# A change to a kernel

A Trainium2 kernel in Tile for eight cores. Each change is traced through the code before it is run; then its result is given, and at the end why.

## The inputs

From the reference program:

~~~python
kernel_name = 'mk_xattn_ffn_d1_seqx_r4_3f722a'
~~~

The reference program's inputs, by name, type and shape, before any split over the cores:

~~~text
x: bfloat16 [4, 512, 256]
ctx_1024: bfloat16 [4, 512, 256]
L0_xattn_igate_kernel: bfloat16 [768, 8]
L0_xattn_igate_bias: bfloat16 [8]
L0_xattn_fgate_kernel: bfloat16 [768, 8]
L0_xattn_fgate_bias: bfloat16 [8]
L0_ffn_w_router: bfloat16 [256, 32]
L0_ffn_w_gate: bfloat16 [32, 256, 256]
L0_ffn_w_up: bfloat16 [32, 256, 256]
L0_ffn_w_down: bfloat16 [32, 256, 256]
~~~

## The kernel

This version passes the check below.

~~~python
import ml_dtypes
import numpy as np
from concourse import mybir
import concourse.bass as bass
dt = mybir.dt
AF = mybir.ActivationFunctionType
OP = mybir.AluOpType
AX = mybir.AxisListType
F32, BF, U32, F16 = dt.float32, dt.bfloat16, dt.uint32, dt.float16
GROUPS = [list(range(8))]
ALL = ("core_a", "core_b", "hbm")
NEG = -1.0e30
SQE = float(np.sqrt(32.0e-6))
LQS = float(np.log(1.0 / 32.0 ** 0.5))
def _const_a():
    j, i = np.arange(128)[:, None], np.arange(128)[None, :]
    c = np.zeros((128, 400), np.float32)
    c[:, 0:128] = j == i
    c[:, 128:256] = -(j <= i).astype(np.float32)
    c[:, 256:384] = np.where(j <= i, 0.0, -30000.0)
    for h in range(8):
        c[[64 + h, 96 + h], 384 + h] = 1.0
        c[[64 + h, 96 + h], 392 + h] = -1.0
    return c.astype(ml_dtypes.bfloat16)
def _const_b():
    blk = np.zeros((128, 8, 64), np.float32)
    e = np.zeros((128, 2, 4, 32), np.float32)
    for h in range(8):
        blk[[h, 32 + h], h] = 1.0
        blk[[64 + h, 96 + h], h] = -1.0
        e[[64 + h, 96 + h], h % 2, h // 2] = 1.0
    return np.concatenate([blk.reshape(128, 512), e.reshape(128, 256), -e.reshape(128, 256)], 1).astype(ml_dtypes.bfloat16)
def _const_c():
    j, i = np.arange(128)[:, None], np.arange(128)[None, :]
    u = (j < i).astype(np.float32)
    ui = (j <= i).astype(np.float32)
    e = np.arange(32)
    row = lambda v: np.broadcast_to(np.asarray(v, np.float32).reshape(1, -1), (128, np.size(v)))
    tab = ((e >> 1) & 1) * 1280 + (e >> 2) * 160 + (e & 1) * 80
    reset = np.tile([0.0] + [1.0] * 7, 4)
    before = (np.arange(3)[None, :] < (np.arange(8) // 2)[:, None]).astype(np.float32)
    return np.concatenate([u - 1, ui - 1, u, ui, u, u, row(e), row(tab), row(np.arange(4) * 80 + 1), row(reset), row(before)], 1).astype(ml_dtypes.bfloat16)
def input_shard_spec():
    return {
        "x": (("core_a", "core_b"), None, None),
        "ctx_1024": (("core_a", "core_b"), None, None),
        "L0_ffn_w_gate": (ALL, None, None),
        "L0_ffn_w_up": (ALL, None, None),
        "L0_ffn_w_down": (ALL, None, None),
    }
def kernel(tc, ins, outs):
    nc = tc.nc
    V, S, T, P = nc.vector, nc.scalar, nc.tensor, nc.gpsimd
    x, ctx = ins["x"], ins["ctx_1024"]
    out = outs[0]
    pid = nc.partition_id()
    own = bass.ds(pid % 2, 1)
    with (
        tc.sbuf_pool(name="sb", bufs=1) as sb,
        tc.psum_pool(name="ps", bufs=2) as ps,
        tc.tile_pool(name="dr", bufs=1, space=bass.MemoryType.DRAM) as dr,
    ):
        def t(shape, dtype, name):
            return sb.tile(shape, dtype, name=name)
        def pt(shape, dtype, name, tag):
            return ps.tile(shape, dtype, name=name, tag=tag)
        dc = nc.inline_tensor(_const_c(), name="const_c")
        da = nc.inline_tensor(_const_a(), name="const_a")
        db = nc.inline_tensor(_const_b(), name="const_b")
        xin = t([128, 4, 256], BF, "xin")
        xsrc = x[0].rearrange("(n p) d -> p n d", p=128)
        nc.sync.dma_start(out=xin[:, 0:2], in_=xsrc[:, 0:2])
        nc.scalar.dma_start(out=xin[:, 2:4], in_=xsrc[:, 2:4])
        cin = t([128, 4, 256], BF, "cin")
        nc.sync.dma_start(out=cin[:], in_=ctx[0].rearrange("(n p) d -> p n d", p=128))
        S.preload_act_table_set("natural_log_exp_and_others")
        ca = t([128, 400], BF, "ca")
        nc.sync.dma_start(out=ca[:], in_=da[:, :])
        wi = t([128, 6, 8], BF, "wi")
        nc.sync.dma_start(out=wi[:], in_=ins["L0_xattn_igate_kernel"].rearrange("(k p) h -> p k h", p=128))
        wf = t([128, 6, 8], BF, "wf")
        nc.scalar.dma_start(out=wf[:], in_=ins["L0_xattn_fgate_kernel"].rearrange("(k p) h -> p k h", p=128))
        bias = t([1, 2, 8], BF, "bias")
        nc.sync.dma_start(out=bias[:, 0, :], in_=ins["L0_xattn_igate_bias"][None, :])
        nc.scalar.dma_start(out=bias[:, 1, :], in_=ins["L0_xattn_fgate_bias"][None, :])
        cb = t([128, 1024], BF, "cb")
        nc.sync.dma_start(out=cb[:], in_=db[:, :])
        RB = t([128, 4, 512], BF, "RB")
        nc.sync.dma_start(out=RB[0:64], in_=db[0:64, 0:512].unsqueeze(1).broadcast_to([64, 4, 512]))
        xo = t([128, 2, 256], BF, "xo")
        nc.sync.dma_start(out=xo[:], in_=x[0].rearrange("(a p c) d -> p a c d", a=2, c=2)[:, :, own, :].rearrange("p a c d -> p (a c) d"))
        wr = t([128, 2, 33], BF, "wr")
        P.memset(wr[:, :, 32:33], 1.0)
        nc.sync.dma_start(out=wr[:, :, 0:32], in_=ins["L0_ffn_w_router"].rearrange("(k p) e -> p k e", p=128))
        NC = 6 * 128 + 32 + 32 + 4 + 32 + 24
        cc_ = t([128, NC], BF, "cc_")
        nc.sync.dma_start(out=cc_[:], in_=dc[:, :])
        wg = t([128, 4, 2, 256], BF, "wg")
        nc.sync.dma_start(out=wg[:], in_=ins["L0_ffn_w_gate"].rearrange("e (k p) f -> p e k f", p=128))
        wu = t([128, 4, 2, 256], BF, "wu")
        nc.sync.dma_start(out=wu[:], in_=ins["L0_ffn_w_up"].rearrange("e (k p) f -> p e k f", p=128))
        wd = t([128, 4, 2, 256], BF, "wd")
        nc.sync.dma_start(out=wd[:], in_=ins["L0_ffn_w_down"].rearrange("e (k p) f -> p e k f", p=128))
        idb, nub, maskf, sel, nsel = ca[:, 0:128], ca[:, 128:256], ca[:, 256:384], ca[:, 384:392], ca[:, 392:400]
        blk = cb[:, 0:512]
        ehp = cb[:, 512:768].rearrange("p (r c) -> p r c", r=2)
        ehn = cb[:, 768:1024].rearrange("p (r c) -> p r c", r=2)
        onesb = t([128, 128], BF, "onesb")
        V.memset(onesb[:], 1.0)
        negb = t([128, 128], BF, "negb")
        V.memset(negb[:], -1.0)
        c_eps5 = t([128, 1], F32, "c_eps5")
        V.memset(c_eps5[:], 1e-5)
        c_eps6 = t([128, 1], F32, "c_eps6")
        V.memset(c_eps6[:], 1e-6)
        c_d = t([128, 1], F32, "c_d")
        V.memset(c_d[:], SQE * 1e-6)
        c_q = t([128, 1], F32, "c_q")
        V.memset(c_q[:], LQS)
        alh = t([128, 2, 4, 128], BF, "alh")
        V.memset(alh[:], 0.0)
        qbd = t([128, 4, 4, 2, 64], BF, "qbd")
        P.memset(qbd[:], 0.0)
        zf = t([128, 128], F32, "zf")
        P.memset(zf[:], 0.0)
        asp = t([128, 512], BF, "asp")
        P.memset(asp[64:128, :], 1.0)
        mS = t([128, 4, 33], BF, "mS")
        V.memset(mS[:], 0.0)
        for g in range(4):
            V.memset(mS[32 * g:32 * g + 32, g, :], 1.0)
        va = t([128, 4, 8, 33], BF, "va")
        P.memset(va[:, :, :, 32:33], 1.0)
        P.tensor_copy(va[:, :, :, 0:32], cin[:].rearrange("p n (h d) -> p n h d", h=8))
        W = t([128, 6, 2, 8], BF, "W")
        P.tensor_copy(W[:, :, 0, :].rearrange("p k (g r) -> p k g r", g=4), wi[:].rearrange("p k (r g) -> p k g r", g=4))
        P.tensor_copy(W[:, :, 1, :].rearrange("p k (g r) -> p k g r", g=4), wf[:].rearrange("p k (r g) -> p k g r", g=4))
        bp = t([1, 2, 8], BF, "bp")
        P.tensor_copy(bp[:].rearrange("p a (g r) -> p a g r", g=4), bias[:].rearrange("p a (r g) -> p a g r", g=4))
        tab_e = cc_[:, 768:800]
        tab_row = cc_[:, 800:832]
        tab4 = cc_[:, 832:836]
        reset = cc_[:, 836:868]
        before = cc_[:, 868:892].rearrange("p (k b) -> p k b", k=8)
        ub1, ui1 = cc_[:, 0:128], cc_[:, 128:256]
        stack = cc_[:, 256:768].rearrange("p (s c i) -> p s c i", s=2, c=2)
        msch = tc.manual_schedule(engines={mybir.EngineType.PE, mybir.EngineType.Activation, mybir.EngineType.DVE})
        msch.__enter__()
        st = t([128, 4, 6], F32, "st")
        mv = t([128, 4, 2], F32, "mv")
        rs = t([128, 4], F32, "rs")
        qn = t([128, 4, 256], BF, "qn")
        for f in range(2):
            n2 = slice(2 * f, 2 * f + 2)
            for n in (2 * f, 2 * f + 1):
                V.bn_stats(st[:, n, :], xin[:, n, :])
            for n in (2 * f, 2 * f + 1):
                V.bn_aggr(mv[:, n, :], st[:, n, :])
            S.activation(rs[:, n2], mv[:, n2, 1], AF.Ln, bias=c_eps5[:])
            S.activation(rs[:, n2], rs[:, n2], AF.Exp, scale=-0.5)
        for n in range(4):
            V.tensor_scalar(qn[:, n, :], xin[:, n, :], mv[:, n, 0:1], rs[:, n:n + 1], OP.subtract, OP.mult)
        kT = t([128, 2, 512], BF, "kT")
        for d in range(2):
            tp = pt([128, 512], BF, f"tc{d}", "w")
            for n in range(4):
                T.transpose(tp[:, n * 128:n * 128 + 128], cin[:, n, d * 128:d * 128 + 128], idb)
            S.copy(kT[:, d, :], tp[:])
        qT = t([128, 2, 512], BF, "qT")
        tq = [pt([128, 512], BF, f"tq{d}", "sc") for d in range(2)]
        for n in range(4):
            for d in range(2):
                T.transpose(tq[d][:, n * 128:n * 128 + 128], qn[:, n, d * 128:d * 128 + 128], idb)
        V.tensor_copy(qT[:, 0, :], tq[0][:])
        S.copy(qT[:, 1, :], tq[1][:])
        AT = pt([64, 512], F32, "AT", "s")
        GN = pt([128, 80], F32, "GN", "s")
        G = GN[:, 0:64].rearrange("p (n a h) -> p n a h", n=4, a=2)
        NL = GN[:, 64:80].rearrange("p (a h) -> p a h", a=2)
        T.matmul(GN[:, 0:64].rearrange("p (n c) -> p n c", n=4), lhsT=onesb[0:1, :], rhs=bp[:].rearrange("p a h -> p (a h)").unsqueeze(1).broadcast_to([1, 4, 16]), start=True, stop=False, skip_group_check=True)
        for n in range(4):
            g = GN[:, 16 * n:16 * n + 16]
            js = slice(n * 128, n * 128 + 128)
            for k in range(2):
                T.matmul(g, lhsT=kT[:, k, js], rhs=W[:, 2 + k].rearrange("p a h -> p (a h)"), start=False, stop=False, skip_group_check=True)
                T.matmul(g, lhsT=kT[:, k, js], rhs=W[:, 4 + k].rearrange("p a h -> p (a h)"), start=False, stop=False, skip_group_check=True)
        for k in range(2):
            for n in range(4):
                T.matmul(GN[:, 16 * n:16 * n + 16], lhsT=qT[:, k, n * 128:n * 128 + 128], rhs=W[:, k].rearrange("p a h -> p (a h)"), start=False, stop=(k == 1), skip_group_check=True)
        L = [None] * 4
        def mask_mm(n):
            L[n] = pt([128, 512], F32, f"L{n}", "w")
            T.matmul(L[n][:].rearrange("p (k i) -> p k i", k=8), lhsT=idb, rhs=mask[:].unsqueeze(1).broadcast_to([128, 8, 64]), start=True, stop=False)
        nuo = t([128, 64], BF, "nuo")
        P.tensor_copy(nuo[:], ca[:, 128:256].rearrange("p (q c) -> p q c", c=2)[:, :, own].rearrange("p q c -> p (q c)"))
        mask = t([128, 64], BF, "mask")
        P.tensor_copy(mask[:], ca[:, 256:384].rearrange("p (q c) -> p q c", c=2)[:, :, own].rearrange("p q c -> p (q c)"))
        qo = t([128, 2, 4, 64], BF, "qo")
        qv = qT[:].rearrange("p r (n q c) -> p r n q c", n=4, c=2)
        for g in range(4):
            gs = slice(32 * g, 32 * g + 32)
            (V if g < 2 else P).tensor_copy(qbd[gs, :, g, :, :], qv[gs, :, :, :, own].rearrange("p r n q c -> p n r (q c)"))
        P.tensor_copy(qo[:], qv[:, :, :, :, own].rearrange("p r n q c -> p r n (q c)"))
        Sc = [None] * 4
        def warm(o, k):
            w = o.shape[-1]
            for _ in range(k):
                T.matmul(o, lhsT=idb, rhs=kT[:, 0, 0:w], start=True, stop=True)
        Sc[0] = pt([128, 4, 2, 64], F32, "Sc0", "sc")
        wtile = Sc[0][:].rearrange("p g r i -> p (g r i)")
        mask_mm(0)
        mask_mm(1)
        az = t([128, 4, 8], F32, "az")
        S.activation(az[:], G[:, :, 1, :], AF.Abs)
        S.activation(az[:], az[:], AF.Exp, scale=-1.0)
        S.activation(az[:], az[:], AF.Ln, bias=1.0)
        lf = t([128, 4, 8], F32, "lf")
        V.scalar_tensor_tensor(lf[:], G[:, :, 1, :], 0.0, az[:], OP.min, OP.subtract)
        lfs = t([128, 2, 4, 8], BF, "lfs")
        V.tensor_copy(lfs[:, 0], lf[:])
        V.tensor_tensor(lfs[:, 1], lf[:], lfs[:, 0], OP.subtract)
        for s in range(2):
            T.matmul(G[:, :, 0, :], lhsT=nub, rhs=lfs[:, s], start=False, stop=False, skip_group_check=True)
            for J in range(3):
                T.matmul(G[:, J + 1:4, 0, :], lhsT=negb[:], rhs=lfs[:, s, J, :].unsqueeze(1).broadcast_to([128, 3 - J, 8]), start=False, stop=(s == 1), skip_group_check=True)
        warm(wtile, 1)
        lp = t([128, 2, 8], F32, "lp")
        P.tensor_tensor(lp[:, 0], lf[:, 0], lf[:, 1], OP.add)
        P.tensor_tensor(lp[:, 1], lp[:, 0], lf[:, 2], OP.add)
        lps = t([128, 2, 4, 8], BF, "lps")
        P.tensor_copy(lps[:, 0, 1, :], lf[:, 0])
        P.tensor_copy(lps[:, 0, 2:4, :], lp[:])
        P.tensor_tensor(lps[:, 1, 1, :], lf[:, 0], lps[:, 0, 1, :], OP.subtract)
        P.tensor_tensor(lps[:, 1, 2:4, :], lp[:], lps[:, 0, 2:4, :], OP.subtract)
        nws = t([128, 32], F32, "nws")
        ig = G[:, :, 0, :]
        al4 = alh[:].rearrange("p s n (q h) -> p s n q h", q=4)
        V.tensor_copy(al4[:, 0, :, 2:4, 0:8], ig.unsqueeze(2).broadcast_to([128, 4, 2, 8]))
        S.copy(al4[:, 0, :, 0, 0:8], ig)
        V.tensor_tensor(al4[:, 1, :, 1:4, 0:8], ig.unsqueeze(2).broadcast_to([128, 4, 3, 8]), al4[:, 0, :, 2:3, 0:8].broadcast_to([128, 4, 3, 8]), OP.subtract)
        AFt = pt([128, 512], F32, "AFt", "u")
        for s in range(2):
            for n in range(4):
                T.matmul(AFt[64:128, n * 128:n * 128 + 128], lhsT=alh[:, s, n, 64:128], rhs=idb, start=(s == 0 and n == 0), stop=(s == 1), skip_group_check=True)
        for s in range(2):
            for n in range(4):
                T.matmul(AT[:, n * 128:n * 128 + 128], lhsT=alh[:, s, n, 0:64], rhs=idb, start=(s == 0 and n == 0), stop=(s == 1), skip_group_check=True)
        def sc_mm(n):
            if Sc[n] is None:
                Sc[n] = pt([128, 4, 2, 64], F32, f"Sc{n}", "sc")
            for r in range(2):
                T.matmul(Sc[n][:, :, r, :], lhsT=kT[:, r, n * 128:n * 128 + 128], rhs=qbd[:, n, :, r, :], start=True, stop=True)
        WS = pt([128, 32], F32, "WS", "u")
        for d in range(2):
            T.matmul(WS[:], lhsT=negb[:], rhs=wr[:, d, 0:32], start=(d == 0), stop=(d == 1))
        sc_mm(0)
        sc_mm(1)
        ml = t([128, 512], F32, "ml")
        mlo = ml[:].rearrange("p (n q c) -> p n q c", n=4, c=2)[:, :, :, own].rearrange("p n q c -> p n (q c)")
        mle = ml[:].rearrange("p (n i) -> p n i", n=4)[:, 0:3, 127]
        Ms = t([128, 4, 64], BF, "Ms")
        Rs = t([128, 3], BF, "Rs")
        D = [t([128, 512], BF, f"D{n}") for n in range(4)]
        C = [t([128, 4, 2, 64], BF, f"C{n}") for n in range(4)]
        def scan(n):
            js = slice(n * 128, n * 128 + 128)
            ini = NEG if n == 0 else ml[64:128, n * 128 - 1:n * 128]
            V.tensor_tensor_scan(ml[64:128, js], zf[64:128, :], AFt[64:128, js], ini, OP.add, OP.max)
        def mhi(n):
            S.copy(Ms[64:128, n], mlo[64:128, n])
        def mlw(n):
            V.tensor_tensor(Ms[96:128, n], mlo[96:128, n], Ms[96:128, n], OP.subtract)
        def rbm(n):
            (P if n == 3 else V).tensor_tensor(RB[64:128, n, :].rearrange("p (k i) -> p k i", k=8), blk[64:128, :].rearrange("p (k i) -> p k i", k=8), Ms[64:128, n, :].unsqueeze(1).broadcast_to([64, 8, 64]), OP.mult)
        def rbl(n):
            if L[n] is None:
                mask_mm(n)
            T.matmul(L[n][:], lhsT=asp[:, n * 128:n * 128 + 128], rhs=RB[:, n, :], start=False, stop=True)
        def dexp(n):
            S.activation(D[n][:], L[n][:], AF.Exp, bias=c_q[:])
        def cmul(n):
            V.tensor_tensor(C[n][:].rearrange("p g r i -> p (g r i)"), Sc[n][:].rearrange("p g r i -> p (g r i)"), D[n][:], OP.mult)
        U = [pt([128, 264], F32, "U0", "u"), None]
        warm(U[0][:], 3)
        OFF = [0, 192, 320]
        eq = t([128, 2, 384], BF, "eq")
        qt = t([128, 2, 384], BF, "qt")
        Sb = t([128, 2, 3, 132], BF, "Sb")
        ke = t([128, 3, 256], BF, "ke")
        ee = t([128, 3, 8], BF, "ee")
        en = t([128, 2, 8], F32, "en")
        def diag(n):
            po = slice((n % 2) * 64, (n % 2) * 64 + 64)
            for h in range(8):
                T.matmul(U[n // 2][po, h * 33:h * 33 + 33], lhsT=C[n][:, h % 4, h // 4, :], rhs=va[:, n, h, :], start=(n == 0 and h == 0), stop=True, skip_group_check=True)
        def inter(n):
            po = slice((n % 2) * 64, (n % 2) * 64 + 64)
            for J in range(n):
                c0 = OFF[J] + 64 * (n - 1 - J)
                for r in range(2):
                    T.matmul(U[n // 2][po, r * 132:r * 132 + 132], lhsT=qt[:, r, c0:c0 + 64], rhs=Sb[:, r, J, :], start=(J == 0 and r == 0), stop=False, skip_group_check=True)
        def kexp(J):
            (V if J < 2 else P).tensor_tensor(
                ke[:, J].rearrange("p (r g d) -> p r g d", r=2, g=4),
                cin[:, J].rearrange("p (r g d) -> p r g d", r=2, g=4),
                ee[:, J].rearrange("p (g r) -> p r g", g=4).unsqueeze(3).broadcast_to([128, 2, 4, 32]), OP.mult)
        def eqexp(r):
            EQ = pt([128, 384], F32, f"EQ{r}", "s")
            for J in range(3):
                w = 64 * (3 - J)
                o = EQ[:, OFF[J]:OFF[J] + w]
                T.matmul(o, lhsT=ehn[64:128, r, :], rhs=Ms[64:128, J + 1:4, :].rearrange("p n i -> p (n i)"), start=True, stop=False)
                T.matmul(o, lhsT=ehp[64:128, r, :], rhs=Rs[64:128, J:J + 1].broadcast_to([64, w]), start=False, stop=True)
            S.activation(eq[:, r, :], EQ[:], AF.Exp, bias=c_q[:])
        def qscale(J):
            w = 64 * (3 - J)
            (V if J == 0 else P).tensor_tensor(qt[:, :, OFF[J]:OFF[J] + w], qo[:, :, J + 1:4, :].rearrange("p r n i -> p r (n i)"), eq[:, :, OFF[J]:OFF[J] + w], OP.mult)
        A = [None, None]
        def state(r):
            A[r] = pt([128, 3, 132], F32, f"A{r}", "s" if r else "u")
            for J in range(3):
                T.matmul(A[r][:, J, :], lhsT=ke[:, J, r * 128:r * 128 + 128], rhs=va[:, J, r * 4:r * 4 + 4, :].rearrange("p h d -> p (h d)"), start=True, stop=True)
        def smask(r):
            V.tensor_tensor(Sb[:, r], A[r][:], mS[:].rearrange("p g d -> p (g d)").unsqueeze(1).broadcast_to([128, 3, 132]), OP.mult)
        scan(0)
        mhi(0)
        scan(1)
        S.copy(asp[0:64, :], AT[0:64, :])
        mhi(1)
        S.activation(nws[:], WS[:], AF.Copy, scale=1.0 / 256)
        mlw(0)
        scan(2)
        mhi(2)
        rbm(0)
        rbl(0)
        dexp(0)
        V.tensor_copy(Rs[64:128, :], mle[64:128])
        mlw(1)
        V.tensor_tensor(Rs[96:128, :], mle[96:128], Rs[96:128, :], OP.subtract)
        scan(3)
        mhi(3)
        rbm(1)
        rbl(1)
        mlw(2)
        for J in range(3):
            T.matmul(G[:, J, 0, :], lhsT=Rs[64:128, J:J + 1].broadcast_to([64, 128]), rhs=nsel[64:128, :], start=False, stop=True, skip_group_check=True)
        S.activation(ee[:], G[:, 0:3, 0, :], AF.Exp)
        rbm(2)
        mlw(3)
        dexp(1)
        eqexp(0)
        cmul(0)
        kexp(0)
        kexp(1)
        kexp(2)
        for m in range(2):
            o = NL[m * 64:m * 64 + 64]
            for s in range(2):
                T.matmul(o, lhsT=nuo[:], rhs=lfs[:, s, m::2, :], start=False, stop=False, skip_group_check=True)
            for s in range(2):
                if m == 0:
                    T.matmul(o[:, 1, :], lhsT=negb[:, 0:64], rhs=lps[:, s, 2, :], start=False, stop=False, skip_group_check=True)
                else:
                    T.matmul(o, lhsT=negb[:, 0:64], rhs=lps[:, s, 1::2, :], start=False, stop=False, skip_group_check=True)
        for n in range(4):
            T.matmul(NL[(n % 2) * 64:(n % 2) * 64 + 64, n // 2, :], lhsT=Ms[64:128, n, :], rhs=nsel[64:128, :], start=False, stop=True, skip_group_check=True)
        S.activation(en[:], NL, AF.Exp)
        rbl(2)
        dexp(2)
        rbm(3)
        cmul(1)
        state(0)
        state(1)
        eqexp(1)
        diag(0)
        sc_mm(2)
        rbl(3)
        dexp(3)
        smask(0)
        smask(1)
        qscale(0)
        qscale(1)
        qscale(2)
        cmul(2)
        sc_mm(3)
        U[1] = pt([128, 264], F32, "U1", "u")
        inter(1)
        diag(1)
        inter(2)
        diag(2)
        io320 = t([128, 320], F16, "io320")
        P.iota(io320[:], pattern=[[1, 320]], base=1, channel_multiplier=0, allow_small_or_imprecise_dtypes=True)
        io4 = t([128, 4], BF, "io4")
        P.tensor_copy(io4[:], tab_e[:, bass.ds(pid * 4, 4)])
        bsel = t([128, 3], F32, "bsel")
        P.tensor_copy(bsel[:], before[:, bass.ds(pid, 1), :].rearrange("p k b -> p (k b)"))
        wb = t([128, 3, 128], BF, "wb")
        for b in range(3):
            P.tensor_scalar(wb[:, b, :], onesb[:], bsel[:, b:b + 1], None, OP.mult)
        mC = t([128, 2, 128], BF, "mC")
        for k in range(2):
            P.tensor_copy(mC[:, k, :], stack[:, k, bass.ds(pid % 2, 1), :].rearrange("p c i -> p (c i)"))
        xt = t([128, 2, 256], BF, "xt")
        base = t([128, 2, 256], F32, "base")
        rt = t([128, 2], BF, "rt")
        gate = t([128, 2], F32, "gate")
        xall = [t([128, 8, 256], BF, f"xall{a}") for a in range(2)]
        rall = t([128, 4, 2, 2], BF, "rall")
        x1 = t([128, 2, 256], F32, "x1")
        den = t([128, 2, 8], F32, "den")
        ssq = t([128, 2, 8], F32, "ssq")
        fac = t([128, 2, 8], F32, "fac")
        mv2 = t([128, 2, 2], F32, "mv2")
        r2 = t([128, 2], F32, "r2")
        i8 = t([128, 2, 8], U32, "i8")
        m8 = t([128, 2, 8], F32, "m8")
        lgs = [None, None]
        def denom(r):
            u = U[r][:].rearrange("p (k g d) -> p k g d", k=2, g=4)[:, :, :, 32]
            d = den[:, r, :].rearrange("p (k g) -> p k g", k=2)
            V.scalar_tensor_tensor(d, u, -1.0, en[:, r, :].rearrange("p (g k) -> p k g", g=4), OP.mult, OP.max)
            V.scalar_tensor_tensor(d, d, 1e18, u, OP.min, OP.max)
            S.activation(den[:, r, :], den[:, r, :], AF.Square, scale=SQE, bias=c_d[:])
        sq = t([128, 2, 8, 32], F32, "sq")
        def square(r):
            S.activation(sq[:, r], U[r][:].rearrange("p (h d) -> p h d", h=8)[:, :, 0:32], AF.Square)
        with tc.collective(replica_groups=GROUPS, shared_outs=[xall[0][:], xall[1][:], rall[:]], sems=3) as cc:
            cmul(3)
            inter(3)
            diag(3)
            square(0)
            denom(0)
            V.tensor_reduce(ssq[:, 0, :], sq[:, 0], AX.X, OP.add)
            square(1)
            denom(1)
            V.tensor_reduce(ssq[:, 1, :], sq[:, 1], AX.X, OP.add)
            V.tensor_tensor(fac[:], ssq[:], den[:], OP.add)
            S.activation(fac[:], fac[:], AF.Ln, scale=1.0 / 32)
            S.activation(fac[:], fac[:], AF.Exp, scale=-0.5)
            for r in range(2):
                V.tensor_tensor(x1[:, r, :].rearrange("p (h d) -> p h d", h=8), U[r][:].rearrange("p (h d) -> p h d", h=8)[:, :, 0:32], fac[:, r, :].unsqueeze(2).broadcast_to([128, 8, 32]), OP.mult)
            x1b = t([128, 2, 256], BF, "x1b")
            tps = [pt([128, 2, 128], BF, f"tx{r}", "w") for r in range(2)]
            xT = t([128, 2, 2, 128], BF, "xT")
            for r in range(2):
                V.tensor_tensor(x1b[:, r, :], x1[:, r, :], xo[:, r, :], OP.add)
                for d in range(2):
                    T.transpose(tps[r][:, d, :], x1b[:, r, d * 128:d * 128 + 128], idb)
            for r in range(2):
                V.tensor_tensor(x1[:, r, :], x1[:, r, :], xo[:, r, :], OP.add)
            st2 = t([128, 2, 6], F32, "st2")
            for r in range(2):
                V.bn_stats(st2[:, r, :], x1[:, r, :])
            for r in range(2):
                V.bn_aggr(mv2[:, r, :], st2[:, r, :])
            lc = t([128, 2, 32], F32, "lc")
            for r in range(2):
                S.copy(xT[:, r], tps[r][:])
                lgs[r] = pt([128, 33], F32, f"lg{r}", "s")
                for d in range(2):
                    T.matmul(lgs[r][:], lhsT=xT[:, r, d, :], rhs=wr[:, d, :], start=(d == 0), stop=(d == 1))
            S.activation(r2[:], mv2[:, :, 1], AF.Ln, bias=c_eps5[:])
            S.activation(r2[:], r2[:], AF.Exp, scale=-0.5)
            for r in range(2):
                V.scalar_tensor_tensor(lc[:, r, :], nws[:], lgs[r][:, 32:33], lgs[r][:, 0:32], OP.mult, OP.add)
            for r in range(2):
                V.max(m8[:, r, :], lc[:, r, :])
            for r in range(2):
                V.max_index(i8[:, r, :], m8[:, r, :], lc[:, r, :])
            V.tensor_copy(rt[:], i8[:, :, 0])
            for r in range(2):
                V.tensor_scalar(xt[:, r, :], x1[:, r, :], mv2[:, r, 0:1], r2[:, r:r + 1], OP.subtract, OP.mult)
            ir = cc.remote_dma_broadcast_einops(rall[:].rearrange("p b c a -> p (b c) a"), rt[:], remote_sem=cc.sems[1], repeat="R p a -> S p R a")
            i0 = cc.remote_dma_broadcast_einops(xall[0][:], xt[:, 0, :], remote_sem=cc.sems[0], repeat="R p f -> S p R f")
            i1 = cc.remote_dma_broadcast_einops(xall[1][:], xt[:, 1, :], remote_sem=cc.sems[2], repeat="R p f -> S p R f")
            P.tensor_tensor(base[:], x1[:], xt[:], OP.add)
            nm = t([128, 2], F32, "nm")
            V.scalar_tensor_tensor(nm[:], m8[:, :, 0], -1.0, r2[:], OP.mult, OP.mult)
            pe = t([128, 2, 32], F32, "pe")
            sm = t([128, 2], F32, "sm")
            for r in range(2):
                S.activation(pe[:, r, :], lc[:, r, :], AF.Exp, scale=r2[:, r:r + 1], bias=nm[:, r:r + 1], accum_out=sm[:, r:r + 1])
            wt2 = pt([128, 512], F32, "wt2", "sc")
            warm(wt2[:, 0:256], 11)
            cc.wait_inc(cc.sems[1], ir, acquire=[rall[:]])
            cc.wait_inc(cc.sems[0], i0, acquire=[xall[0][:]])
            cc.wait_inc(cc.sems[2], i1, acquire=[xall[1][:]])
        rf = rall[:].rearrange("p b c a -> p (b c a)")
        OH = t([128, 16, 4], BF, "OH")
        V.tensor_tensor(OH[:], rf.unsqueeze(2).broadcast_to([128, 16, 4]), io4[:].unsqueeze(1).broadcast_to([128, 16, 4]), OP.is_equal)
        ov5 = OH[:].rearrange("p (b c a) e -> p b c a e", b=4, c=2)
        E1 = t([128, 4, 4, 2], BF, "E1")
        V.tensor_tensor(E1[:].rearrange("p e b a -> p b a e"), ov5[:, :, 0], ov5[:, :, 1], OP.add)
        E2 = t([128, 32], BF, "E2")
        V.tensor_tensor_scan(E2[:], reset, E1[:].rearrange("p e b a -> p (e b a)"), 0.0, OP.mult, OP.add)
        PO = pt([128, 16, 4], F32, "PO", "w")
        po5 = PO[:].rearrange("p (b c a) e -> p b c a e", b=4, c=2)
        T.matmul(PO[:].rearrange("p s e -> p (s e)"), lhsT=ub1, rhs=OH[:].rearrange("p s e -> p (s e)"), start=True, stop=False, skip_group_check=True)
        T.matmul(po5[:, :, 0], lhsT=ub1, rhs=ov5[:, :, 1], start=False, stop=False, skip_group_check=True)
        T.matmul(po5[:, :, 1], lhsT=ui1, rhs=ov5[:, :, 0], start=False, stop=False, skip_group_check=True)
        for c in range(2):
            T.matmul(po5[:, :, c], lhsT=onesb[:], rhs=E2[:].rearrange("p (e b a) -> p b a e", e=4, b=4), start=False, stop=True, skip_group_check=True)
        se = t([128, 16, 4], F32, "se")
        V.scalar_tensor_tensor(se[:].rearrange("p s e -> p (s e)"), PO[:].rearrange("p s e -> p (s e)"), 80.0, OH[:].rearrange("p s e -> p (s e)"), OP.is_lt, OP.mult)
        pe4 = t([128, 16, 4], F32, "pe4")
        V.tensor_tensor(pe4[:], PO[:], tab4.unsqueeze(1).broadcast_to([128, 16, 4]), OP.add)
        V.tensor_tensor(pe4[:], pe4[:], se[:], OP.mult)
        cl = t([128, 16], F32, "cl")
        V.tensor_reduce(cl[:], pe4[:], AX.X, OP.add)
        dz = t([128, 2], F32, "dz")
        S.activation(dz[:], cl[:, 0:2], AF.Silu)
        warm(wt2[:, 0:256], 7)
        sl = t([128, 16, 320], BF, "sl")
        ncl = t([128, 16], F32, "ncl")
        sab = t([128, 3, 320], F16, "sab")
        V.tensor_scalar(ncl[:], cl[:], -1.0, None, OP.mult)
        XP = [pt([128, 2, 160], F32, f"XP{h}", "sc") for h in range(2)]
        for a in range(2):
            for R in range(8):
                k = a * 8 + R
                j = 2 * R + a
                if k in (5, 10, 15):
                    q = (5, 10, 15).index(k)
                    S.activation(sab[:, q, :], io320[:], AF.Abs, bias=ncl[:, j:j + 1])
                    S.activation(sl[:, k, :], sab[:, q, :], AF.Relu, scale=-1.0, bias=1.0)
                elif k in (7, 12):
                    P.tensor_scalar(sl[:, k, :], io320[:], cl[:, j:j + 1], None, OP.is_equal)
                else:
                    V.tensor_scalar(sl[:, k, :], io320[:], cl[:, j:j + 1], None, OP.is_equal)
        def gather(h, a, rs=range(8)):
            for R in rs:
                k = a * 8 + R
                for d in range(2):
                    T.matmul(XP[h][:, d, :], lhsT=xall[a][:, R, d * 128:d * 128 + 128], rhs=sl[:, k, h * 160:h * 160 + 160], start=(k == 0 and d == 0), stop=(k == 15), skip_group_check=True)
        X = [t([128, 2, 160], BF, f"X{h}") for h in range(2)]
        act = [t([128, 2, 160], BF, f"act{h}") for h in range(2)]
        y = [t([80, 2, 256], BF, f"y{h}") for h in range(2)]
        def xevac(h):
            V.tensor_copy(X[h][:], XP[h][:])
        def up(h):
            gp = pt([128, 2, 160], F32, f"gp{h}", "w")
            upp = pt([128, 2, 160], F32, f"up{h}", "s")
            for o, w in ((gp, wg), (upp, wu)):
                for f in range(2):
                    for e in range(2):
                        for d in range(2):
                            T.matmul(o[:, f, e * 80:e * 80 + 80], lhsT=w[:, 2 * h + e, d, f * 128:f * 128 + 128], rhs=X[h][:, d, e * 80:e * 80 + 80], start=(d == 0), stop=(d == 1))
            si = t([128, 2, 160], F32, f"si{h}")
            S.activation(si[:], gp[:], AF.Silu)
            V.tensor_tensor(act[h][:], si[:], upp[:], OP.mult)
        def down(h):
            yp = [pt([80, 256], F32, f"yp{h}{e}", "sc" if h else "u") for e in range(2)]
            for e in range(2):
                for f in range(2):
                    T.matmul(yp[e][:], lhsT=act[h][:, f, e * 80:e * 80 + 80], rhs=wd[:, 2 * h + e, f, :], start=(f == 0), stop=(f == 1))
            V.tensor_copy(y[h][:, 0, :], yp[0][:])
            S.copy(y[h][:, 1, :], yp[1][:])
        OHf = t([128, 4, 4, 32], BF, "OHf")
        F1 = t([128, 3, 2, 32], BF, "F1")
        F2 = t([128, 3, 32], BF, "F2")
        OHo = t([128, 2, 2, 32], BF, "OHo")
        gi = t([128, 2], U32, "gi")
        ge = t([128, 2], F32, "ge")
        def owner_a():
            V.tensor_tensor(OHf[:].rearrange("p b s e -> p (b s) e"), rf.unsqueeze(2).broadcast_to([128, 16, 32]), tab_e.unsqueeze(1).broadcast_to([128, 16, 32]), OP.is_equal)
            V.tensor_tensor(F1[:], OHf[:, 0:3, 0:2, :], OHf[:, 0:3, 2:4, :], OP.add)
            V.tensor_tensor(F2[:], F1[:, :, 0, :], F1[:, :, 1, :], OP.add)
            V.tensor_copy(OHo[:].rearrange("p c a e -> p (c a) e"), OHf[:, bass.ds(pid // 2, 1), :, :].rearrange("p b s e -> p (b s) e"))
        def owner_b():
            V.reciprocal(gate[:], sm[:])
            PW = pt([128, 2, 32], F32, "PW", "w")
            for k in range(2):
                T.matmul(PW[:].rearrange("p a e -> p (a e)"), lhsT=mC[:, k, :], rhs=OHo[:, k].rearrange("p a e -> p (a e)"), start=(k == 0), stop=False, skip_group_check=True)
                T.matmul(PW[:, 1, :], lhsT=onesb[:], rhs=OHo[:, k, 0, :], start=False, stop=False, skip_group_check=True)
            for b in range(3):
                T.matmul(PW[:], lhsT=wb[:, b, :], rhs=F2[:, b, :].unsqueeze(1).broadcast_to([128, 2, 32]), start=False, stop=(b == 2), skip_group_check=True)
            sw = t([128, 2, 32], F32, "sw")
            V.scalar_tensor_tensor(sw[:].rearrange("p a e -> p (a e)"), PW[:].rearrange("p a e -> p (a e)"), 80.0, OHo[:, bass.ds(pid % 2, 1)].rearrange("p c a e -> p (c a e)"), OP.is_lt, OP.mult)
            pw = t([128, 2, 32], F32, "pw")
            V.tensor_tensor(pw[:], PW[:], tab_row.unsqueeze(1).broadcast_to([128, 2, 32]), OP.add)
            V.tensor_tensor(pw[:], pw[:], sw[:], OP.mult)
            gf = t([128, 2], F32, "gf")
            V.tensor_reduce(gf[:], pw[:], AX.X, OP.add)
            V.tensor_copy(gi[:], gf[:])
            V.tensor_reduce(ge[:], sw[:], AX.X, OP.add)
            V.tensor_tensor(ge[:], ge[:], gate[:], OP.mult)
        yd = dr.tile([2, 8, 2, 80, 256], BF, name="yd")
        with tc.collective(replica_groups=GROUPS, shared_outs=[yd[:]], sems=2) as cc:
            gather(0, 0)
            gather(0, 1)
            xevac(0)
            gather(1, 0, range(0, 5))
            owner_a()
            up(0)
            gather(1, 0, range(5, 8))
            gather(1, 1)
            xevac(1)
            down(0)
            j0 = cc.remote_dma_broadcast_einops(yd[0].rearrange("r e p f -> p r e f"), y[0][:], remote_sem=cc.sems[0], repeat="R p e f -> S p R e f")
            up(1)
            down(1)
            j1 = cc.remote_dma_broadcast_einops(yd[1].rearrange("r e p f -> p r e f"), y[1][:], remote_sem=cc.sems[1], repeat="R p e f -> S p R e f")
            owner_b()
            cc.wait_inc(cc.sems[0], j0, acquire=[yd[0]])
            cc.wait_inc(cc.sems[1], j1, acquire=[yd[1]])
        yg = t([128, 2, 256], BF, "yg")
        fin = t([128, 2, 256], BF, "fin")
        fall = [t([128, 4, 2, 256], BF, f"fall{a}") for a in range(2)]
        ov = out.rearrange("b (a p c) d -> a p b (c d)", a=2, c=2)
        ydf = yd[:].rearrange("h r e p f -> (h r e p) f")
        with tc.collective(replica_groups=GROUPS, shared_outs=[fall[0][:], fall[1][:]], sems=2) as cc:
            inc = [None, None]
            for a in range(2):
                P.indirect_dma_start(out=yg[:, a, :], out_offset=None, in_=ydf, in_offset=bass.IndirectOffsetOnAxis(ap=gi[:, a:a + 1], axis=0))
            for a in range(2):
                V.scalar_tensor_tensor(fin[:, a, :], yg[:, a, :], ge[:, a:a + 1], base[:, a, :], OP.mult, OP.add)
                inc[a] = cc.remote_dma_broadcast_einops(fall[a][:].rearrange("p b c f -> p (b c) f"), fin[:, a, :], remote_sem=cc.sems[a], repeat="R p f -> S p R f")
            for a in range(2):
                cc.wait_inc(cc.sems[a], inc[a], acquire=[fall[a][:]])
        nc.sync.dma_start(out=ov[0], in_=fall[0][:].rearrange("p b c f -> p b (c f)"))
        nc.scalar.dma_start(out=ov[1], in_=fall[1][:].rearrange("p b c f -> p b (c f)"))
        msch.__exit__(None, None, None)
~~~

## The check

Each version is built for the chip and then run in the instruction-level simulator with its race detector on. The run must end, and the outputs must be finite and agree with the reference within bounds. A version can fail by a data race, a semaphore race, a deadlock, NaN or inf, wrong values, a read of memory that it has not written, or a refusal by the build. The simulator fills memory that was never written with NaN and refuses most reads of bytes that still belong to an earlier tile. Tile gives a tile its slot at its first write; tiles of one tag take their slots in the order in which the code first writes them, while other ready work may be reordered; a deadlock over slots is found when the kernel is built.

## Change 1, to the kernel above

~~~diff
--- before.py
+++ after.py
@@ -2,6 +2,7 @@
 import numpy as np
 from concourse import mybir
 import concourse.bass as bass
+from concourse.replica_groups import get_cc_xor_peer_info
 dt = mybir.dt
 AF = mybir.ActivationFunctionType
 OP = mybir.AluOpType
@@ -609,14 +610,20 @@
         ov = out.rearrange("b (a p c) d -> a p b (c d)", a=2, c=2)
         ydf = yd[:].rearrange("h r e p f -> (h r e p) f")
         with tc.collective(replica_groups=GROUPS, shared_outs=[fall[0][:], fall[1][:]], sems=2) as cc:
-            inc = [None, None]
             for a in range(2):
                 P.indirect_dma_start(out=yg[:, a, :], out_offset=None, in_=ydf, in_offset=bass.IndirectOffsetOnAxis(ap=gi[:, a:a + 1], axis=0))
             for a in range(2):
                 V.scalar_tensor_tensor(fin[:, a, :], yg[:, a, :], ge[:, a:a + 1], base[:, a, :], OP.mult, OP.add)
-                inc[a] = cc.remote_dma_broadcast_einops(fall[a][:].rearrange("p b c f -> p (b c) f"), fin[:, a, :], remote_sem=cc.sems[a], repeat="R p f -> S p R f")
-            for a in range(2):
-                cc.wait_inc(cc.sems[a], inc[a], acquire=[fall[a][:]])
+            for arm in tc.SwitchCoreId([mybir.EngineType.Pool], n=256):
+                rank = arm.logical % 8
+                first = arm.logical - rank
+                for a in range(2):
+                    peer = get_cc_xor_peer_info(arm.logical, rank, node_id_4=arm.node_id_4)
+                    cc.remote_dma(fall[a][:, rank // 2, rank % 2, :], fin[:, a, :], remote_sem=cc.sems[a], pid=peer.peer_pid, routing_id=peer.peer_routing_id, dma_engine_mask=peer.peer_dma_mask)
+                if rank == 0:
+                    for a in range(2):
+                        total = sum(bin(get_cc_xor_peer_info(first + r, r, node_id_4=arm.node_id_4).peer_dma_mask).count("1") for r in range(8))
+                        cc.wait_inc(cc.sems[a], total, acquire=[fall[a][:]])
         nc.sync.dma_start(out=ov[0], in_=fall[0][:].rearrange("p b c f -> p b (c f)"))
         nc.scalar.dma_start(out=ov[1], in_=fall[1][:].rearrange("p b c f -> p b (c f)"))
         msch.__exit__(None, None, None)
~~~

### Trace

1. The hunks, in order.
   - Hunk 1 imports `get_cc_xor_peer_info`. It touches no buffer.
   - Hunk 2 drops the list `inc`, the two `cc.remote_dma_broadcast_einops` calls into `fall[0]` and `fall[1]`, and the two unconditional waits `cc.wait_inc(cc.sems[a], inc[a], acquire=[fall[a][:]])`.
   - It adds a `tc.SwitchCoreId` over the Pool engine with n=256. Each arm issues two `cc.remote_dma` calls that write `fall[a][:, rank // 2, rank % 2, :]` from `fin[:, a, :]`, signalling `cc.sems[a]`.
   - Only in arms with `rank == 0` does it add two waits on `cc.sems[a]`, with a computed `total`.
   - No PSUM bank, pool tag or tile shape changes. The two output DMAs after the collective are unchanged.

2. The destinations in `fall` come first.
   - The old call viewed `fall[a]`, shaped [128, 4, 2, 256], as `p (b c) f`, and `repeat="R p f -> S p R f"` put sender R at flat block R.
   - The new index is (`rank // 2`, `rank % 2`). Rank 0 gives (0,0), flat 0. Rank 1 gives (0,1), flat 1. Rank 5 gives (2,1), flat 5. Rank 7 gives (3,1), flat 7.
   - The flat index is 2*(rank // 2) + rank % 2 = rank each time, so the block layout agrees with the old one.
   - Eight senders fill eight different [128, 256] blocks, so no two senders overlap in one destination tile.

3. Which core receives? The call is `get_cc_xor_peer_info(arm.logical, rank, ...)`, and its name says the peer is the logical id XOR the second argument.
   - With logical 0, rank 0, the peer is 0, the core itself.
   - With logical 1, rank 1, the peer is 1 ^ 1 = 0.
   - With logical 5, rank 5, the peer is 0. With logical 7, rank 7, the peer is 0.
   - For a group starting at 8, logical 13 has rank 5, and 13 ^ 5 = 8, which is `first`.
   - The offset is `rank` for both values of a, so every send from the group goes to its first core. No call in any arm names a different receiver.

4. Operand legality. `fin[:, a, :]` is a [128, 256] BF tile slice in SBUF, and `fall[a][:, b, c, :]` is [128, 256] BF in SBUF. Shapes and dtypes match, and no PSUM operand is given to a DMA. The source `fin` is written by `V.scalar_tensor_tensor(fin[:, a, :], ...)` for both a before the switch in program order. The arms read it on Pool's side, and Tile records that write-then-read dependency and emits the wait. The suspicion that `fin` is sent before it is computed closes there.

5. The semaphore count at rank 0.
   - `total` sums the set bits of `peer_dma_mask` over r = 0..7, calling the helper with (`first + r`, r). These are the same arguments that sender r used, so the masks counted are the masks sent.
   - The Trainium skill says that each participating DMA engine posts its own increment after its data, so a sum over engines is a coherent form of total. The old `inc[a]` is a returned value, so it gives no number to compare against.
   - The scale per mask bit, and whether a self-send at r = 0 gets an ordinary mask, lie in the helper and `cc.remote_dma`, whose bodies are left out.
   - If each bit is one increment, the wait needs every increment of all eight senders on `sems[a]`. `sems[0]` and `sems[1]` are separate, so a=1 traffic cannot meet the a=0 wait.

6. Can the missing waits hang a core? In arms with rank 1 to 7 there is no `wait_inc`, but step 3 shows that no one increments `cc.sems` on those cores. Nothing there waits for a signal that never arrives, and no increments are left over unread. Rank 0 waits for eight senders, and all eight arms issue their sends unconditionally. No cycle is visible in these lines. How the collective's closing code treats a semaphore waited on in only some arms is left out.

7. The loop bounds of the switch. With n=256, the arms have logical 0 to 255. `arm.logical % 8` gives 0 to 7, and `first` is a multiple of 8. Arm 255 has rank 7 and first 248. The eight members of a group share one `first`, so the index arithmetic holds at both ends. Only one arm runs per core, so each core issues two sends.

8. Next, the readers of `fall`.
   - After the collective, outside any arm, every core runs `nc.sync.dma_start(out=ov[0], in_=fall[0][:]...)` and `nc.scalar.dma_start(out=ov[1], in_=fall[1][:]...)`.
   - On the rank 0 core the bytes come from the eight senders, ordered by the wait with `acquire=[fall[a][:]]`.
   - On rank 1, who writes local `fall[0]`? The tile is created in `fall = [t([128, 4, 2, 256], BF, ...)]` with no memset. The old broadcast from every rank was the sole filler. In the new code core 1 sends its `fin` to core 0, and even its own block (0,1) is written on core 0, not locally.
   - So all 8 blocks × 256 columns of both `fall[0]` and `fall[1]` on core 1 are unwritten.
   - The same holds on ranks 2 to 7. Seven cores copy both halves of `out` from unwritten SBUF.

9. What do those bytes hold? `sb` has bufs=1, and `t` gives every tile its own name, so `fall0` and `fall1` share no tag with an earlier tile. Being listed in `shared_outs` names them as remote destinations but puts no data in them. Never-written memory is filled with NaN, and the plain BF copy carries NaN into `out`. Core 0 alone has a finite result. Declaring `fall` as a shared output may satisfy a build-time notion of a write, in which case the NaN shows at the outputs rather than as a refused read.

10. Is there a race on core 0 between arriving data and the output DMA? The waits in the rank 0 arm acquire both `fall` tiles in full, and the output DMAs follow the switch. Given the count in step 5, that ordering holds there. The send to self uses the same semaphore and is counted by r = 0. This place closes.

11. Weighing.
   - The gather to the first core is itself coherent: blocks, masks and waits match under the printed arithmetic.
   - The certain consequence on every schedule is step 8: ranks 1 to 7 write `out` from `fall` tiles that no core fills.
   - Whether the check takes outputs from all eight cores or from the first one only is not printed. The passing kernel built a complete `out` on every core, which fits a replicated output that is checked everywhere. If only the first core's copy is compared, the change would survive.
   - Smaller risks are the increment scale in step 5 and the collective's treatment of waits inside arms.
   - The forecast is NaN in the outputs of the seven non-zero ranks, with the possibility of a pass kept open.

Verdict before the run: it produces NaN or inf (chance of passing: 36 in 100).

### Result

The version read memory that it had not written, or went out of bounds.

~~~text
concourse.bass_interp.WorkerFailure: Worker process crashed during simulation: 2 (exit code 1), 3 (exit code 1), 4 (exit code 1), 5 (exit code 1), 6 (exit code 1), 7 (exit code 1), 8 (exit code 1)
Worker 2 raised RuntimeError: Attempt to read data for sbuf tensor fall0_807 (id: 123) accessed memory that's uninitialized
(The other workers' errors are in this exception's `raised`, and on stderr.)
~~~

## Why change 1 failed

Another version passed the same check. Against the failing version:

~~~diff
--- before.py
+++ after.py
@@ -401,6 +401,9 @@
         mC = t([128, 2, 128], BF, "mC")
         for k in range(2):
             P.tensor_copy(mC[:, k, :], stack[:, k, bass.ds(pid % 2, 1), :].rearrange("p c i -> p (c i)"))
+        fall = [t([128, 4, 2, 256], BF, f"fall{a}") for a in range(2)]
+        for a in range(2):
+            P.memset(fall[a][:], 0.0)
         xt = t([128, 2, 256], BF, "xt")
         base = t([128, 2, 256], F32, "base")
         rt = t([128, 2], BF, "rt")
@@ -606,7 +609,6 @@
             cc.wait_inc(cc.sems[1], j1, acquire=[yd[1]])
         yg = t([128, 2, 256], BF, "yg")
         fin = t([128, 2, 256], BF, "fin")
-        fall = [t([128, 4, 2, 256], BF, f"fall{a}") for a in range(2)]
         ov = out.rearrange("b (a p c) d -> a p b (c d)", a=2, c=2)
         ydf = yd[:].rearrange("h r e p f -> (h r e p) f")
         with tc.collective(replica_groups=GROUPS, shared_outs=[fall[0][:], fall[1][:]], sems=2) as cc:
~~~

Before the change, every rank's broadcast filled block R of `fall[a]` on all eight cores. The new `cc.remote_dma(fall[a][:, rank // 2, rank % 2, :], ...)` takes its receiver from `get_cc_xor_peer_info(arm.logical, rank, ...)`. Its body is not printed, but its name and the `total` summed only under `if rank == 0` place all eight blocks on the group's first core.

Ranks 1 to 7 receive nothing, and no local line writes their `fall` tiles. Yet `nc.sync.dma_start(out=ov[0], in_=fall[0][:]...)` and its `fall[1]` twin stand outside the arms and run on every core. The join pads the arms without a wait up to the largest count, so those cores do not hang there; they reach the read. The message names a tile `fall0` as uninitialized and lists seven failed workers, 2 to 8. The deciding rule, in the message, is that SBUF must be written before it is read.

The repair creates `fall` earlier and adds `P.memset(fall[a][:], 0.0)`. This defines the bytes but delivers no result to ranks 1 to 7, whose copies become zeros; it silences the check rather than restoring the gather to all. Without the memset, on a chip (not run), those cores would store whatever bytes their `fall` tiles held. Whether anything uses their `out` is not printed.

The trace in hindsight. The forecast was right about the cause but not about how it shows: it expected NaN, and the run stopped at a refused read. Step 8 decided the cause: seven cores read `fall` tiles that nothing fills.

Step 9 is false where it says "the NaN shows at the outputs rather than as a refused read"; the read of `fall0` itself was refused, so "the plain BF copy carries NaN into `out`" in the same step is false too. Step 11 repeats this with "NaN in the outputs of the seven non-zero ranks". Its "If only the first core's copy is compared, the change would survive" is also false: the refused read ends the run on seven cores before any output is compared.

Step 3 rested on the helper's name, and step 6 left the collective's treatment of partial waits open; the join's padding answers it. Seven failed workers fit ranks 1 to 7. The zero-filled version's pass indicates, likely, that those copies are not held to the reference. The scale per mask bit in step 5 stays unprinted.

To carry over. When a broadcast to all cores becomes a send to one core, check every later read of the destination that still runs on all cores, and find who writes those bytes on each core that no longer receives.
